# Schedule clock origin and resource-free times in the hybrid conv, attention and MoE kernel

A Trainium2 kernel in Tile, reviewed for correctness before it was run.

## The reference

~~~python
import numpy as np
import jax
import jax.numpy as jnp
def _softmax(x, axis=-1):
    return jax.nn.softmax(x, axis=axis)
def _gelu(x):
    return jax.nn.gelu(x, approximate=True)
def _silu(x):
    return jax.nn.silu(x)
def _sigmoid(x):
    return jax.nn.sigmoid(x)
def _layernorm(x, axis=-1, eps=1e-5):
    m = jnp.mean(x, axis=axis, keepdims=True)
    v = jnp.var(x, axis=axis, keepdims=True)
    return (x - m) / jnp.sqrt(v + eps)
def _scatter_add(tgt, idx, src, axis=0):
    return tgt.at[idx].add(src)
def _segment_sum(src, seg, n):
    return jax.ops.segment_sum(src, seg, n)
kernel_name = 'mk_conv_attn_hybrid_d2_conv_nchw384_d136e6'
def setup_inputs(seed: int = 0):
    np.random.seed(seed)
    _w = jnp.asarray
    def _rec_inputs():
        import jax
        import jax.numpy as jnp
        _gk = jax.random.key(seed)
        x = -0.001003 + 1 * jax.random.normal(jax.random.fold_in(_gk, 1), (4, 384, 32, 32), jnp.float32)
        return x
    x = _rec_inputs()
    def _L0_conv_setup():
        import jax, jax.numpy as jnp
        import numpy as np
        D_MODEL = 192
        D_STATE = 16
        SSM_RATIO = 2.0
        D_INNER = int(SSM_RATIO * D_MODEL)
        DT_RANK = int(np.ceil(D_MODEL / 16))
        K_GROUP = 4
        BATCH, HH, WW = (4, 32, 32)
        DT_MIN, DT_MAX = (0.001, 0.1)
        LN_EPS = 1e-05
        def _cross_scan(x):
            B, D, H, W = x.shape
            x0 = x.reshape(B, D, H * W)
            x1 = jnp.transpose(x, (0, 1, 3, 2)).reshape(B, D, H * W)
            return jnp.stack([x0, x1, x0[..., ::-1], x1[..., ::-1]], axis=1)
        def _cross_merge(ys, H, W):
            B, K, D, L = ys.shape
            y0 = ys[:, 0]
            y2 = ys[:, 2][..., ::-1]
            yt = ys[:, 1] + ys[:, 3][..., ::-1]
            yt = jnp.transpose(yt.reshape(B, D, W, H), (0, 1, 3, 2)).reshape(B, D, L)
            return y0 + y2 + yt
        def _selective_scan(u, dt, A, Bs, Cs):
            dt_l = jnp.moveaxis(dt, -1, 0)
            u_l = jnp.moveaxis(u, -1, 0)
            B_l = jnp.moveaxis(Bs, -1, 0)
            C_l = jnpp_move = jnp.moveaxis(Cs, -1, 0)
            def step(h, inp):
                dtt, ut, bt, ct = inp
                dA = jnp.exp(dtt[..., None] * A)
                h = h * dA + (dtt * ut)[..., None] * bt[:, :, None, :]
                y = jnp.einsum('bkdn,bkn->bkd', h, ct)
                return (h, y)
            h0 = jnp.zeros(u.shape[:3] + (A.shape[-1],), dtype=u.dtype)
            _, ys = jax.lax.scan(step, h0, (dt_l, u_l, B_l, C_l))
            return jnp.moveaxis(ys, 0, -1)
        key = jax.random.key(seed)
        ks = jax.random.split(key, 6)
        x = jax.random.normal(ks[0], (BATCH, D_INNER, HH, WW), dtype=jnp.float32)
        x_proj_weight = jax.random.normal(ks[1], (K_GROUP, DT_RANK + 2 * D_STATE, D_INNER), dtype=jnp.float32) * D_INNER ** (-0.5)
        dt_projs_weight = jax.random.normal(ks[2], (K_GROUP, D_INNER, DT_RANK), dtype=jnp.float32) * DT_RANK ** (-0.5)
        dt = jnp.exp(jax.random.uniform(ks[3], (K_GROUP, D_INNER)) * (np.log(DT_MAX) - np.log(DT_MIN)) + np.log(DT_MIN))
        dt = jnp.clip(dt, 0.0001, None)
        dt_projs_bias = dt + jnp.log(-jnp.expm1(-dt))
        A = jnp.tile(jnp.arange(1, D_STATE + 1, dtype=jnp.float32)[None, :], (K_GROUP * D_INNER, 1))
        A_logs = jnp.log(A)
        Ds = jnp.ones((K_GROUP * D_INNER,), dtype=jnp.float32)
        ln_weight = jnp.ones((D_INNER,), dtype=jnp.float32)
        ln_bias = jnp.zeros((D_INNER,), dtype=jnp.float32)
        return {'x': x, 'x_proj_weight': x_proj_weight, 'dt_projs_weight': dt_projs_weight, 'dt_projs_bias': dt_projs_bias, 'A_logs': A_logs, 'Ds': Ds, 'ln_weight': ln_weight, 'ln_bias': ln_bias}
    _L0_conv_all = _L0_conv_setup()
    _L0_conv_in = {k: v for k, v in _L0_conv_all.items() if k in ('x_proj_weight', 'dt_projs_weight', 'dt_projs_bias', 'A_logs', 'Ds', 'ln_weight', 'ln_bias', )}
    del _L0_conv_all
    def _L1_attn_setup():
        import jax, jax.numpy as jnp
        import numpy as np
        B, T, C = (16, 2048, 384)
        HEAD = 384
        key = jax.random.key(seed)
        kx, kq, kk, kv = jax.random.split(key, 4)
        s = 1.0 / np.sqrt(C)
        return {'x': jax.random.normal(kx, (B, T, C), dtype=jnp.float32), 'Wq': jax.random.normal(kq, (C, HEAD), dtype=jnp.float32) * s, 'Wk': jax.random.normal(kk, (C, HEAD), dtype=jnp.float32) * s, 'Wv': jax.random.normal(kv, (C, HEAD), dtype=jnp.float32) * s}
    _L1_attn_all = _L1_attn_setup()
    _L1_attn_in = {k: v for k, v in _L1_attn_all.items() if k in ('Wq', 'Wk', 'Wv', )}
    del _L1_attn_all
    def _L1_ffn_setup():
        import jax, jax.numpy as jnp
        import numpy as np
        NUM_EXPERTS = 4
        TOP_K = 2
        DIM = 384
        HID = 4 * DIM
        key = jax.random.key(seed)
        ks = jax.random.split(key, 5)
        B, S = (16, 2048)
        scale_in = 1.0 / np.sqrt(DIM)
        scale_hid = 1.0 / np.sqrt(HID)
        return {'x': jax.random.normal(ks[0], (B, S, DIM), dtype=jnp.float32), 'gate_w': jax.random.normal(ks[1], (DIM, NUM_EXPERTS), dtype=jnp.float32) * scale_in, 'gate_b': jnp.zeros((NUM_EXPERTS,), dtype=jnp.float32), 'w1': jax.random.normal(ks[2], (NUM_EXPERTS, DIM, HID), dtype=jnp.float32) * scale_in, 'b1': jnp.zeros((NUM_EXPERTS, HID), dtype=jnp.float32), 'w2': jax.random.normal(ks[3], (NUM_EXPERTS, HID, DIM), dtype=jnp.float32) * scale_hid, 'b2': jnp.zeros((NUM_EXPERTS, DIM), dtype=jnp.float32)}
    _L1_ffn_all = _L1_ffn_setup()
    _L1_ffn_in = {k: v for k, v in _L1_ffn_all.items() if k in ('gate_w', 'gate_b', 'w1', 'b1', 'w2', 'b2', )}
    del _L1_ffn_all
    return {
        "x": x,
        "L0_conv_x_proj_weight": _L0_conv_in["x_proj_weight"],
        "L0_conv_dt_projs_weight": _L0_conv_in["dt_projs_weight"],
        "L0_conv_dt_projs_bias": _L0_conv_in["dt_projs_bias"],
        "L0_conv_A_logs": _L0_conv_in["A_logs"],
        "L0_conv_Ds": _L0_conv_in["Ds"],
        "L0_conv_ln_weight": _L0_conv_in["ln_weight"],
        "L0_conv_ln_bias": _L0_conv_in["ln_bias"],
        "L1_attn_Wq": _L1_attn_in["Wq"],
        "L1_attn_Wk": _L1_attn_in["Wk"],
        "L1_attn_Wv": _L1_attn_in["Wv"],
        "L1_ffn_gate_w": _L1_ffn_in["gate_w"],
        "L1_ffn_gate_b": _L1_ffn_in["gate_b"],
        "L1_ffn_w1": _L1_ffn_in["w1"],
        "L1_ffn_b1": _L1_ffn_in["b1"],
        "L1_ffn_w2": _L1_ffn_in["w2"],
        "L1_ffn_b2": _L1_ffn_in["b2"],
    }
def reference(x, L0_conv_x_proj_weight, L0_conv_dt_projs_weight, L0_conv_dt_projs_bias, L0_conv_A_logs, L0_conv_Ds, L0_conv_ln_weight, L0_conv_ln_bias, L1_attn_Wq, L1_attn_Wk, L1_attn_Wv, L1_ffn_gate_w, L1_ffn_gate_b, L1_ffn_w1, L1_ffn_b1, L1_ffn_w2, L1_ffn_b2):
    import jax
    import jax.numpy as jnp
    def _L0_conv_ref(x, x_proj_weight, dt_projs_weight, dt_projs_bias, A_logs, Ds, ln_weight, ln_bias):
        import jax, jax.numpy as jnp
        import numpy as np
        D_MODEL = 192
        D_STATE = 16
        SSM_RATIO = 2.0
        D_INNER = int(SSM_RATIO * D_MODEL)
        DT_RANK = int(np.ceil(D_MODEL / 16))
        K_GROUP = 4
        BATCH, HH, WW = (4, 32, 32)
        DT_MIN, DT_MAX = (0.001, 0.1)
        LN_EPS = 1e-05
        def _cross_scan(x):
            B, D, H, W = x.shape
            x0 = x.reshape(B, D, H * W)
            x1 = jnp.transpose(x, (0, 1, 3, 2)).reshape(B, D, H * W)
            return jnp.stack([x0, x1, x0[..., ::-1], x1[..., ::-1]], axis=1)
        def _cross_merge(ys, H, W):
            B, K, D, L = ys.shape
            y0 = ys[:, 0]
            y2 = ys[:, 2][..., ::-1]
            yt = ys[:, 1] + ys[:, 3][..., ::-1]
            yt = jnp.transpose(yt.reshape(B, D, W, H), (0, 1, 3, 2)).reshape(B, D, L)
            return y0 + y2 + yt
        def _selective_scan(u, dt, A, Bs, Cs):
            dt_l = jnp.moveaxis(dt, -1, 0)
            u_l = jnp.moveaxis(u, -1, 0)
            B_l = jnp.moveaxis(Bs, -1, 0)
            C_l = jnpp_move = jnp.moveaxis(Cs, -1, 0)
            def step(h, inp):
                dtt, ut, bt, ct = inp
                dA = jnp.exp(dtt[..., None] * A)
                h = h * dA + (dtt * ut)[..., None] * bt[:, :, None, :]
                y = jnp.einsum('bkdn,bkn->bkd', h, ct)
                return (h, y)
            h0 = jnp.zeros(u.shape[:3] + (A.shape[-1],), dtype=u.dtype)
            _, ys = jax.lax.scan(step, h0, (dt_l, u_l, B_l, C_l))
            return jnp.moveaxis(ys, 0, -1)
        B, D, H, W = x.shape
        K = x_proj_weight.shape[0]
        N = D_STATE
        R = dt_projs_weight.shape[-1]
        L = H * W
        xs = _cross_scan(x)
        x_dbl = jnp.einsum('bkdl,kcd->bkcl', xs, x_proj_weight)
        dts, Bs, Cs = (x_dbl[:, :, :R], x_dbl[:, :, R:R + N], x_dbl[:, :, R + N:])
        dts = jnp.einsum('bkrl,kdr->bkdl', dts, dt_projs_weight)
        A = -jnp.exp(A_logs.astype(jnp.float32)).reshape(K, D, N)
        dt = jax.nn.softplus(dts.astype(jnp.float32) + dt_projs_bias.astype(jnp.float32)[None, :, :, None])
        u = xs.astype(jnp.float32)
        Bs = Bs.astype(jnp.float32)
        Cs = Cs.astype(jnp.float32)
        ys = _selective_scan(u, dt, A, Bs, Cs)
        ys = ys + Ds.astype(jnp.float32).reshape(K, D)[None, :, :, None] * u
        y = _cross_merge(ys, H, W).reshape(B, D, H, W)
        yc = jnp.transpose(y, (0, 2, 3, 1))
        mu = jnp.mean(yc, axis=-1, keepdims=True)
        var = jnp.mean((yc - mu) ** 2, axis=-1, keepdims=True)
        yc = (yc - mu) * jax.lax.rsqrt(var + LN_EPS) * ln_weight + ln_bias
        y = jnp.transpose(yc, (0, 3, 1, 2)).astype(x.dtype)
        return jax.nn.gelu(y, approximate=False)
    def _L1_attn_ref(x, Wq, Wk, Wv):
        import jax, jax.numpy as jnp
        import numpy as np
        B, T, C = (16, 2048, 384)
        HEAD = 384
        Bc, Tc, Cc = x.shape
        q = jnp.einsum('btc,ch->bth', x, Wq)
        k = jnp.einsum('btc,ch->bth', x, Wk)
        v = jnp.einsum('btc,ch->bth', x, Wv)
        scale = Cc ** (-0.5)
        wei = jnp.einsum('bth,bsh->bts', q, k) * scale
        causal = jnp.tril(jnp.ones((Tc, Tc), dtype=bool))
        wei = jnp.where(causal, wei, -jnp.inf)
        wei = jax.nn.softmax(wei, axis=-1)
        out = jnp.einsum('bts,bsh->bth', wei, v)
        return out
    def _L1_ffn_ref(x, gate_w, gate_b, w1, b1, w2, b2):
        import jax, jax.numpy as jnp
        import numpy as np
        NUM_EXPERTS = 4
        TOP_K = 2
        DIM = 384
        HID = 4 * DIM
        scores = jnp.einsum('bsd,de->bse', x, gate_w) + gate_b
        probs = jax.nn.softmax(scores, axis=-1)
        topk_vals, topk_idx = jax.lax.top_k(probs, TOP_K)
        mask = jnp.sum(jax.nn.one_hot(topk_idx, NUM_EXPERTS, dtype=probs.dtype), axis=-2)
        masked = probs * mask
        masked = masked / (jnp.sum(masked, axis=-1, keepdims=True) + 1e-09)
        h = jax.nn.gelu(jnp.einsum('bsd,edh->ebsh', x, w1) + b1[:, None, None, :], approximate=False)
        y = jnp.einsum('ebsh,ehd->ebsd', h, w2) + b2[:, None, None, :]
        out = jnp.einsum('bse,ebsd->bsd', masked, y)
        return out
    def _gn(v, G=32, eps=1e-5):
        B_, C_, H_, W_ = v.shape
        g = v.reshape(B_, G, C_ // G, H_, W_)
        m = jnp.mean(g, axis=(2, 3, 4), keepdims=True)
        s = jnp.var(g, axis=(2, 3, 4), keepdims=True)
        return ((g - m) / jnp.sqrt(s + eps)).reshape(v.shape)
    def _ln_c(v, eps=1e-6):
        m = jnp.mean(v, axis=1, keepdims=True)
        s = jnp.var(v, axis=1, keepdims=True)
        return (v - m) / jnp.sqrt(s + eps)
    def _ln_t(v, eps=1e-5):
        m = jnp.mean(v, axis=-1, keepdims=True)
        s = jnp.var(v, axis=-1, keepdims=True)
        return (v - m) / jnp.sqrt(s + eps)
    def _to_tokens(v):
        B_, C_, H_, W_ = v.shape
        return v.reshape(B_, C_, H_ * W_).transpose(0, 2, 1)
    def _from_tokens(t, like):
        B_, C_, H_, W_ = like.shape
        return t.transpose(0, 2, 1).reshape(B_, C_, H_, W_)
    x = x + _L0_conv_ref(_gn(x), L0_conv_x_proj_weight, L0_conv_dt_projs_weight, L0_conv_dt_projs_bias, L0_conv_A_logs, L0_conv_Ds, L0_conv_ln_weight, L0_conv_ln_bias)
    t = _to_tokens(x)
    t = t + _L1_attn_ref(_ln_t(t), L1_attn_Wq, L1_attn_Wk, L1_attn_Wv)
    t = t + _L1_ffn_ref(_ln_t(t), L1_ffn_gate_w, L1_ffn_gate_b, L1_ffn_w1, L1_ffn_b1, L1_ffn_w2, L1_ffn_b2)
    x = _from_tokens(t, x)
    return x
~~~

## The kernel before

This version produced NaN or inf:

~~~text
NonfiniteError: dts_0_2_191 has 131072 nan elements, 100%
~~~

~~~python
from contextlib import ExitStack
import concourse.bass as bass
import concourse.tile as tile
from concourse import mybir
from concourse.masks import make_identity
from concourse._compat import with_exitstack
F32 = mybir.dt.float32
AF = mybir.ActivationFunctionType
ALU = mybir.AluOpType
AX = mybir.AxisListType
PSUM = bass.MemoryType.PSUM
DRAM = bass.MemoryType.DRAM
P = 128
B = 4
C = 384
M = C // P
HW = 32
L = HW * HW
NH = L // 512
K = 4
N = 16
R = 12
E = 4
HID = 4 * C
NF = HID // P
BC0 = 32
XD = BC0 + 2 * N
NEG = -1.0e30
DJ = 32
NI = P // DJ
NQ = N // NI
NJ = P // DJ
NG = C // DJ
NGRP = 32
PAIRS = ((0, 2), (1, 3))
FH = NF // 2
TQ = 256
BANKS = 4
SLOTS = 7
PACE_A = 6.0
PACE_E = 3.9
@with_exitstack
def hybrid_kernel(
    ctx: ExitStack,
    tc: tile.TileContext,
    x: bass.AP,
    w_x: bass.AP,
    w_dt: bass.AP,
    dt_bias: bass.AP,
    a_logs: bass.AP,
    d_skip: bass.AP,
    ln_w: bass.AP,
    ln_b: bass.AP,
    wq: bass.AP,
    wk: bass.AP,
    wv: bass.AP,
    gate_w: bass.AP,
    gate_b: bass.AP,
    w1: bass.AP,
    b1: bass.AP,
    w2: bass.AP,
    b2: bass.AP,
    group: bass.AP,
    out: bass.AP,
):
    nc = tc.nc
    const = ctx.enter_context(tc.tile_pool(name="const", bufs=1))
    dram = ctx.enter_context(tc.tile_pool(name="dram", bufs=1, space=DRAM))
    scr = ctx.enter_context(tc.tile_pool(name="scr", bufs=1, space=DRAM))
    one = ctx.enter_context(tc.tile_pool(name="one", bufs=1))
    sm = ctx.enter_context(tc.tile_pool(name="sm", bufs=2))
    up = ctx.enter_context(tc.tile_pool(name="up", bufs=3))
    bcp = ctx.enter_context(tc.tile_pool(name="bcp", bufs=2))
    dtp = ctx.enter_context(tc.tile_pool(name="dtp", bufs=4))
    dap = ctx.enter_context(tc.tile_pool(name="dap", bufs=3))
    hp = ctx.enter_context(tc.tile_pool(name="hp", bufs=7))
    ap0 = ctx.enter_context(tc.tile_pool(name="ap0", bufs=1))
    htp = ctx.enter_context(tc.tile_pool(name="htp", bufs=2))
    slotp = ctx.enter_context(tc.tile_pool(name="slotp", bufs=1))
    ps_y = ctx.enter_context(tc.tile_pool(name="ps_y", bufs=1, space=PSUM))
    ps_b = ctx.enter_context(tc.tile_pool(name="ps_b", bufs=1, space=PSUM))
    ps_m = ctx.enter_context(tc.tile_pool(name="ps_m", bufs=1, space=PSUM))
    clock = [0]
    due = {}
    def defer(ticks, f):
        due.setdefault(clock[0] + ticks, []).append(f)
    class Shared:
        def __init__(self, n, make, rest):
            self.free = [(-99, i) for i in range(n)]
            self.make, self.rest, self.taken = make, rest, {}
        def ready(self, n=1):
            return len(self.free) >= n and self.free[n - 1][0] <= clock[0]
        def now(self, name, *shape):
            i = self.free.pop(0)[1]
            t = self.make(i, name, *shape)
            self.taken[name] = i
            return t
        def take(self, name, *shape):
            while not self.ready():
                yield "wait", 1
            return self.now(name, *shape)
        def give(self, *names):
            for name in names:
                self.free.append((clock[0] + self.rest, self.taken.pop(name)))
    banks = Shared(
        BANKS, lambda i, name: ps_m.tile([P, 512], F32, tag=f"pm{i}", name=name), 0
    )
    slots = Shared(
        SLOTS, lambda i, name, *shape: slotp.tile(list(shape), F32, tag=f"s{i}", name=name), 1
    )
    def bank(name):
        ps = banks.now(name)
        banks.give(name)
        return ps
    ident = const.tile([P, P], F32, tag="ident", name="ident")
    make_identity(nc, ident)
    mean_w = const.tile([P, P], F32, tag="mean_w", name="mean_w")
    nc.vector.memset(mean_w, 1.0 / C)
    eps = const.tile([P, 1], F32, tag="eps", name="eps")
    nc.vector.memset(eps, 1e-5)
    xn_d = [dram.tile([P, M, L], F32, tag=f"xn_{b}", name=f"xnd_{b}") for b in range(B)]
    t2_d = [dram.tile([P, M, L], F32, tag=f"t2_{b}", name=f"t2d_{b}") for b in range(B)]
    g_d = dram.tile([P, M, C], F32, tag="g", name="g_d")
    def load_image(b):
        u = [up.tile([P, L], F32, tag="u", name=f"x_{b}_{m}") for m in range(M)]
        for m in range(M):
            nc.sync.dma_start(u[m], x[b, m * P : (m + 1) * P, :])
        return u
    first_x = load_image(0)
    grp = ap0.tile([P, M, C], F32, tag="a0", name="grp")
    nc.scalar.dma_start(grp, group.rearrange("(c p) d -> p c d", p=P))
    wx = const.tile([P, M, 2, P], F32, tag="wx", name="wx")
    wdt = const.tile([P, C], F32, tag="wdt", name="wdt")
    for pair, ks in enumerate(PAIRS):
        for i, k in enumerate(ks):
            d0, r0 = 64 * pair + 32 * i, 64 - 64 * pair + 32 * i
            for o, w0 in ((d0, 0), (r0, BC0)):
                nc.scalar.dma_start(
                    wx[:, :, pair, o : o + 32],
                    w_x[:, k, w0 : w0 + 32].rearrange("(c p) j -> p c j", p=P),
                )
            nc.scalar.dma_start(wdt[d0 : d0 + R, :], w_dt[:, k, :])
    dtb = const.tile([P, K, M], F32, tag="dtb", name="dtb")
    nc.scalar.dma_start(dtb, dt_bias)
    lnw = const.tile([P, M], F32, tag="lnw", name="lnw")
    nc.scalar.dma_start(lnw, ln_w)
    lnb = const.tile([P, M], F32, tag="lnb", name="lnb")
    nc.scalar.dma_start(lnb, ln_b)
    dsk = const.tile([P, M, K], F32, tag="dsk", name="dsk")
    nc.scalar.dma_start(dsk, d_skip)
    dsum = const.tile([P, M], F32, tag="dsum", name="dsum")
    nc.vector.tensor_reduce(dsum, dsk, AX.X, ALU.add)
    gsel = const.tile([P, M, NGRP], F32, tag="gsel", name="gsel")
    nc.vector.tensor_copy(gsel, grp[:, :, :: C // NGRP])
    gback = const.tile([NGRP, C], F32, tag="gback", name="gback")
    pgb = bank("pgb")
    for m in range(M):
        nc.tensor.transpose(pgb[:NGRP, m * P : (m + 1) * P], gsel[:, m, :], ident)
    nc.scalar.activation(gback, pgb[:NGRP, :C], AF.Copy, scale=float(C // NGRP))
    a_raw = one.tile([P, K * NG, N], F32, tag="yb", name="a_raw")
    for i in range(NI):
        nc.scalar.dma_start(a_raw[i::NI], a_logs.rearrange("(g d) n -> d g n", d=DJ))
    nc.scalar.activation(a_raw, a_raw, AF.Exp)
    state_i = const.tile([P, NI], F32, tag="state_i", name="state_i")
    nc.vector.tensor_reduce(state_i, ident.rearrange("p (d i) -> p i d", i=NI), AX.X, ALU.add)
    nc.vector.tensor_scalar_mul(state_i, state_i, -1.0)
    a4 = const.tile([P, K * NG, NQ], F32, tag="a4", name="a4")
    nc.vector.memset(a4, 0.0)
    for i in range(NI):
        nc.vector.scalar_tensor_tensor(
            a4, a_raw.rearrange("p g (q i) -> p g q i", i=NI)[:, :, :, i],
            state_i[:, i : i + 1], a4, ALU.mult, ALU.add,
        )
    sel = const.tile([P, DJ], F32, tag="sel", name="sel")
    nc.vector.tensor_reduce(sel, ident.rearrange("p (d i) -> p d i", i=NI), AX.X, ALU.add)
    causal = const.tile([P, P], F32, tag="causal", name="causal")
    nc.gpsimd.memset(causal, 0.0)
    nc.gpsimd.affine_select(
        out=causal, in_=causal, compare_op=ALU.is_ge, fill=NEG, base=0,
        pattern=[[-1, P]], channel_multiplier=1,
    )
    scale = float(C) ** -0.5
    gw = const.tile([P, M, E], F32, tag="gw", name="gw")
    nc.scalar.dma_start(gw, gate_w.rearrange("(c p) e -> p c e", p=P))
    gb = const.tile([P, E], F32, tag="gb", name="gb")
    nc.scalar.dma_start(gb, gate_b.partition_broadcast(P))
    b1s = const.tile([P, E, NF], F32, tag="b1s", name="b1s")
    nc.scalar.dma_start(b1s, b1)
    b2s = const.tile([P, E, M], F32, tag="b2s", name="b2s")
    nc.scalar.dma_start(b2s, b2)
    def order(ins, after, how, reason):
        if after is not None:
            tc.add_manual_dep(
                ins.ins, after.ins.name,
                mybir.DependencyInfo(how, mybir.DependencyReason.DATA), reason=reason,
            )
    rows_d = {}
    dts_d = {}
    for b in range(B):
        for pair, ks in enumerate(PAIRS):
            rows_d[b, pair] = scr.tile(
                [2, 2, N, L], F32, tag=f"rows_{b}_{pair}", name=f"rows_{b}_{pair}"
            )
            for k in ks:
                dts_d[b, k] = scr.tile([2, C, L], F32, tag=f"dts_{b}_{k}", name=f"dts_{b}_{k}")
    def columns(v):
        return v.rearrange("p (h w) -> p w h", w=HW)
    def over_group(v, name):
        ps = yield from banks.take(f"gn_{name}")
        for c in range(M):
            nc.tensor.matmul(
                ps[:NGRP, :1], gsel[:, c, :], v[:, c : c + 1], start=(c == 0), stop=(c == M - 1)
            )
        yield "wait", 1
        g = sm.tile([NGRP, 1], F32, tag="gn_g", name=f"gn_g_{name}")
        nc.vector.tensor_copy(g, ps[:NGRP, :1])
        yield "wait", 1
        for m in range(M):
            nc.tensor.matmul(
                ps[:, 8 + m : 9 + m], gback[:, m * P : (m + 1) * P], g, start=True, stop=True
            )
        yield "wait", 1
        return ps[:, 8 : 8 + M]
    def groupnorm(b, u):
        st = sm.tile([P, M, NH, 6], F32, tag="gn_st", name=f"gn_st_{b}")
        mv = sm.tile([P, M, 2], F32, tag="gn_mv", name=f"gn_mv_{b}")
        for m in range(M):
            for h in range(NH):
                nc.vector.bn_stats(st[:, m, h, :], u[m][:, h * 512 : (h + 1) * 512])
            nc.vector.bn_aggr(mv[:, m, :], st[:, m].rearrange("p h s -> p (h s)"))
            yield "wait", 1
        mean_c = sm.tile([P, M], F32, tag="gn_mc", name=f"gn_mc_{b}")
        nc.vector.tensor_copy(mean_c, mv[:, :, 0])
        yield "wait", 1
        mean = sm.tile([P, M], F32, tag="gn_mean", name=f"gn_mean_{b}")
        ps = yield from over_group(mean_c, f"mean_{b}")
        nc.vector.tensor_copy(mean, ps)
        banks.give(f"gn_mean_{b}")
        dev = sm.tile([P, M], F32, tag="gn_dev", name=f"gn_dev_{b}")
        nc.vector.tensor_sub(dev, mean_c, mean)
        nc.vector.tensor_mul(dev, dev, dev)
        nc.vector.tensor_add(dev, dev, mv[:, :, 1])
        yield "wait", 1
        rstd = sm.tile([P, M], F32, tag="gn_rstd", name=f"gn_rstd_{b}")
        ps = yield from over_group(dev, f"var_{b}")
        nc.scalar.activation(rstd, ps, AF.Sqrt, bias=eps)
        banks.give(f"gn_var_{b}")
        yield "wait", 1
        nc.vector.reciprocal(rstd, rstd)
        for m in range(M):
            nc.vector.tensor_scalar(
                u[m], u[m], mean[:, m : m + 1], rstd[:, m : m + 1], ALU.subtract, ALU.mult
            )
            nc.sync.dma_start(xn_d[b][:, m, :], u[m])
            yield "wait", 1
    def project_x(b, pair, u, xd):
        name = f"bc_{b}_{pair}"
        bc = yield from slots.take(name, P, L)
        mine = slice(64 * pair, 64 * pair + 64)
        other = slice(64 - 64 * pair, 128 - 64 * pair)
        for h in range(NH):
            s = bass.ts(h, 512)
            ps = yield from banks.take(f"pxd_{b}_{pair}_{h}")
            for c in range(M):
                v = u[c][:, s]
                if pair == 1:
                    v = columns(u[c])[:, h * HW // 2 : (h + 1) * HW // 2, :]
                nc.tensor.matmul(ps, wx[:, c, pair, :], v, start=(c == 0), stop=(c == M - 1))
            yield "wait", 1
            nc.scalar.copy(xd[mine, s], ps[mine, :])
            nc.scalar.copy(bc[other, s], ps[other, :])
            banks.give(f"pxd_{b}_{pair}_{h}")
        yield "wait", 1
        nc.sync.dma_start(rows_d[b, pair].rearrange("k j n l -> (k j n) l"), bc[other, :])
        slots.give(name)
    def project_dt(b, pair, i, m, u, xd):
        k = PAIRS[pair][i]
        while not slots.ready(2):
            yield "wait", 1
        dt = slots.now(f"dt_{b}_{k}_{m}", P, L)
        du = slots.now(f"du_{b}_{k}_{m}", P, L)
        r = slice(64 * pair + 32 * i, 64 * pair + 32 * i + R)
        pss = []
        for h in range(NH):
            ps = yield from banks.take(f"pdt_{b}_{k}_{m}_{h}")
            nc.tensor.matmul(
                ps, wdt[r, m * P : (m + 1) * P], xd[r, bass.ts(h, 512)], start=True, stop=True
            )
            pss.append(ps)
        yield "wait", 1
        for h in range(NH):
            (nc.scalar.activation(dt[:, bass.ts(h, 512)], pss[h], AF.Exp, bias=dtb[:, k, m : m + 1]), nc.scalar.activation(dt[:, bass.ts(h, 512)], dt[:, bass.ts(h, 512)], AF.Ln, bias=1.0))
            banks.give(f"pdt_{b}_{k}_{m}_{h}")
        yield "wait", 1
        if pair == 0:
            nc.vector.tensor_mul(du, dt, u[m])
        else:
            nc.vector.tensor_tensor(
                du.rearrange("p (w h) -> p w h", h=HW), dt.rearrange("p (w h) -> p w h", h=HW),
                columns(u[m]), ALU.mult,
            )
        nc.sync.dma_start(dts_d[b, k][0, m * P : (m + 1) * P, :], dt)
        yield "wait", 1
        nc.sync.dma_start(dts_d[b, k][1, m * P : (m + 1) * P, :], du)
        slots.give(f"dt_{b}_{k}_{m}", f"du_{b}_{k}_{m}")
    EACH = NQ * NJ
    IMAGE = M * K * EACH
    def preparation(b):
        u = first_x if b == 0 else load_image(b)
        yield "wait", 3
        yield from groupnorm(b, u)
        xd = one.tile([P, L], F32, tag="xd", name=f"xd_{b}")
        for pair in range(2):
            yield from project_x(b, pair, u, xd)
        for m in range(M):
            for pair in range(2):
                for i in range(2):
                    yield from project_dt(b, pair, i, m, u, xd)
                    if b == 0 and m == 0 and pair == 0 and i == 0:
                        yield "start", 0
                    yield "wait", 0 if b == 0 and m == 0 else 6
    units = [
        dict(b=b, pair=pair, i=i, k=k, m=m, q=q, j=j, name=f"{b}_{m}_{k}_{q}_{j}")
        for b in range(B) for m in range(M) for pair in range(2)
        for i, k in enumerate(PAIRS[pair]) for q in range(NQ) for j in range(NJ)
    ]
    NU = len(units)
    spread = {}
    def spread_dt(n, which, tag):
        u = units[n]
        t = dtp.tile([P, L], F32, tag=tag, name=f"{tag}_{u['name']}")
        g = u["m"] * NJ + u["j"]
        src = dts_d[u["b"], u["k"]][which, g * DJ : (g + 1) * DJ, :]
        src = bass.AP(tensor=src.tensor, offset=src.offset, ap=[src.ap[0], [0, NI], src.ap[1]])
        nc.sync.dma_start(t, src)
        for q in range(NQ):
            spread[tag, n + q * NJ] = t
    def spread_bc(n):
        u = units[n]
        bc = bcp.tile([P, 2, L], F32, tag="bc", name=f"bc_{u['name']}")
        for j in range(2):
            src = rows_d[u["b"], u["pair"]][u["i"], j, u["q"] * NI : (u["q"] + 1) * NI, :]
            src = bass.AP(tensor=src.tensor, offset=src.offset, ap=[[0, DJ], *src.ap])
            nc.sync.dma_start(bc[:, j, :], src)
        for j in range(NJ):
            spread["bc", n + j] = bc
    def fetch(t):
        n = t + 5
        if 0 <= n < NU and n % EACH < NJ:
            spread_dt(n, 0, "dt4")
        n = t + 3
        if 0 <= n < NU and n % EACH < NJ:
            spread_dt(n, 1, "du4")
        if 0 <= n < NU and n % NJ == 0:
            spread_bc(n)
    def decay(n):
        u = units[n]
        u["da"] = dap.tile([P, L], F32, tag="da", name=f"da_{u['name']}")
        g = u["k"] * NG + u["m"] * NJ + u["j"]
        nc.scalar.activation(
            u["da"], spread["dt4", n], AF.Exp, scale=a4[:, g, u["q"] : u["q"] + 1]
        )
    def front(n):
        u = units[n]
        u["v"] = ps_b.tile([P, L], F32, tag="v", name=f"v_{u['name']}")
        return nc.vector.tensor_tensor(u["v"], spread["du4", n], spread["bc", n][:, 0, :], ALU.mult)
    def middle(n):
        u = units[n]
        step = -1 if u["i"] else 1
        u["h"] = hp.tile([P, L], F32, tag="h", name=f"h_{u['name']}")
        nc.vector.tensor_tensor_scan(
            u["h"][:, ::step], u["da"][:, ::step], u["v"][:, ::step], 0.0,
            op0=ALU.mult, op1=ALU.add,
        )
    def back(n, after):
        h = units[n]["h"]
        product = nc.gpsimd.tensor_tensor(h, h, spread["bc", n][:, 1, :], ALU.mult)
        order(product, after, mybir.DependencyClass.Sync, "beside a scan")
    ys = {}
    xes = {}
    def row(n):
        u = units[n]
        b, m = u["b"], u["m"]
        first = u["pair"] == 0 and u["i"] == 0 and u["q"] == 0
        last = u["pair"] == 1 and u["i"] == 1 and u["q"] == NQ - 1
        if first:
            ys[b, m] = ps_y.tile([P, L], F32, tag="y", name=f"y_{u['name']}")
        for half in range(NH):
            for jj in range(NJ):
                h = units[n - NJ + 1 + jj]["h"]
                y = ys[b, m][jj * DJ : (jj + 1) * DJ, bass.ts(half, 512)]
                if u["pair"] == 0:
                    h = h[:, bass.ts(half, 512)]
                else:
                    h = h.rearrange("p (w h) -> p h w", h=HW)
                    h = h[:, half * HW // 2 : (half + 1) * HW // 2, :]
                nc.tensor.matmul(
                    y, sel, h, start=first, stop=last, tile_position=(0, jj * DJ)
                )
        if last:
            defer(2, lambda: evict(b, m))
        elif u["pair"] == 1 and u["i"] == 1 and u["q"] == 0:
            side.append(skip(b, m))
    def skip(b, m):
        xe = yield from slots.take(f"xe_{b}_{m}", P, L)
        nc.sync.dma_start(xe, xn_d[b][:, m, :])
        xes[b, m] = xe
    ybs = {}
    held = []
    def evict(b, m):
        if m == 0:
            assert not held, f"tick {clock[0]}: the image before still needs the buffer"
            ybs[b] = one.tile([P, M, L], F32, tag="yb", name=f"yb_{b}")
        nc.vector.scalar_tensor_tensor(
            ybs[b][:, m, :], xes[b, m], dsum[:, m : m + 1], ys[b, m], ALU.mult, ALU.add
        )
        slots.give(f"xe_{b}_{m}")
        if m == M - 1:
            held.append(b)
            side.append(finish(b))
            waiting.append(behind(b))
    def layernorm(dst, src, name):
        width = dst.shape[2]
        n = width // 512
        mus = []
        for h in range(n):
            mu = yield from banks.take(f"mu_{name}_{h}")
            for c in range(M):
                nc.tensor.matmul(
                    mu, mean_w, src[:, c, bass.ts(h, 512)], start=(c == 0), stop=(c == M - 1)
                )
            mus.append(mu)
            yield "pe", 2.6
        yield "wait", 1
        for h in range(n):
            s = bass.ts(h, 512)
            nc.vector.tensor_tensor(
                dst[:, :, s], src[:, :, s], mus[h].unsqueeze(1).to_broadcast([P, M, 512]),
                ALU.subtract,
            )
            banks.give(f"mu_{name}_{h}")
        sqs = []
        for c in range(M):
            sq = yield from slots.take(f"sq_{name}_{c}", P, width)
            nc.scalar.activation(sq, dst[:, c, :], AF.Square)
            sqs.append(sq)
        yield "wait", 1
        var = yield from banks.take(f"var_{name}")
        for h in range(n):
            for c in range(M):
                for q in range(4):
                    o = h * 512 + q * P
                    nc.tensor.matmul(
                        var[32 * q : 32 * (q + 1), h * P : (h + 1) * P], mean_w[:, :32],
                        sqs[c][:, o : o + P], start=(c == 0), stop=(c == M - 1),
                        tile_position=(0, 32 * q),
                    )
            yield "pe", 1.0
        slots.give(*[f"sq_{name}_{c}" for c in range(M)])
        yield "wait", 1
        rs = sm.tile([P, n, P], F32, tag=f"rs{n}", name=f"rs_{name}")
        nc.scalar.activation(
            rs, var[:, : n * P].rearrange("p (h t) -> p h t", t=P), AF.Sqrt, bias=eps
        )
        banks.give(f"var_{name}")
        yield "wait", 1
        nc.vector.reciprocal(rs, rs)
        yield "wait", 1
        backs = []
        for h in range(n):
            spread_ = yield from banks.take(f"rb_{name}_{h}")
            for q in range(4):
                nc.tensor.matmul(
                    spread_[:, q * P : (q + 1) * P],
                    ident[:, 32 * q : 32 * q + 1].to_broadcast([P, P]), rs[:, h, :],
                    start=True, stop=True,
                )
            backs.append(spread_)
            yield "pe", 1.0
        yield "wait", 1
        for h in range(n):
            s = bass.ts(h, 512)
            nc.vector.tensor_tensor(
                dst[:, :, s], dst[:, :, s], backs[h].unsqueeze(1).to_broadcast([P, M, 512]),
                ALU.mult,
            )
            banks.give(f"rb_{name}_{h}")
    def fold():
        wt = []
        for j, w in enumerate((wq, wk)):
            raw = ap0.tile([P, M, C], F32, tag="a0", name=f"w_raw_{j}")
            nc.scalar.dma_start(raw, w.rearrange("(c p) d -> p c d", p=P))
            t = htp.tile([P, M, C], F32, tag="ht", name=f"w_t_{j}")
            for d in range(M):
                ps = bank(f"pwt_{j}_{d}")
                for c in range(M):
                    nc.tensor.transpose(
                        ps[:, c * P : (c + 1) * P], raw[:, c, d * P : (d + 1) * P], ident
                    )
                nc.scalar.copy(t[:, d, :], ps[:, :C])
            wt.append(t)
        g = ap0.tile([P, M, C], F32, tag="a0", name="g_s")
        for m in range(M):
            ps = bank(f"pg_{m}")
            for d in range(M):
                nc.tensor.matmul(
                    ps[:, :C], wt[0][:, d, m * P : (m + 1) * P], wt[1][:, d, :],
                    start=(d == 0), stop=(d == M - 1),
                )
            nc.scalar.copy(g[:, m, :], ps[:, :C])
        nc.sync.dma_start(g_d, g)
    finished = set()
    def finish(b):
        yb = ybs[b]
        yield from layernorm(yb, yb, f"l0_{b}")
        xrs = []
        for m in range(M):
            xr = yield from slots.take(f"xr_{b}_{m}", P, L)
            nc.sync.dma_start(xr, x[b, m * P : (m + 1) * P, :])
            xrs.append(xr)
        yield "wait", 1
        for m in range(M):
            nc.scalar.activation(
                yb[:, m, :], yb[:, m, :], AF.Gelu, bias=lnb[:, m : m + 1], scale=lnw[:, m : m + 1]
            )
            def add(m=m, xr=xrs[m]):
                nc.vector.tensor_add(yb[:, m, :], xr, yb[:, m, :])
                slots.give(f"xr_{b}_{m}")
                if m == M - 1:
                    finished.add(b)
            defer(2, add)
    def attention(b, yb, fx0):
        xn = ap0.tile([P, M, L], F32, tag="a0", name=f"axn_{b}")
        gw_ = []
        for name, w in ((f"wg_{b}", g_d), (f"wv_{b}", wv.rearrange("(c p) d -> p c d", p=P))):
            ta = yield from slots.take(f"{name}a", P, 2, C)
            nc.sync.dma_start(ta, w[:, :2, :])
            tb = yield from slots.take(f"{name}b", P, C)
            nc.sync.dma_start(tb, w[:, 2, :])
            gw_.append((ta[:, 0, :], ta[:, 1, :], tb))
        yield from layernorm(xn, yb, f"at_{b}")
        yield "wait", 1
        qt = htp.tile([P, M, L], F32, tag="ht", name=f"qt_{b}")
        vt = htp.tile([P, L // P, C], F32, tag="ht", name=f"vt_{b}")
        def copied(dst, ps, name):
            nc.scalar.copy(dst, ps)
            banks.give(name)
        for h in range(NH):
            for m in range(M):
                s = bass.ts(h, 512)
                name = f"pq_{b}_{m}_{h}"
                ps = yield from banks.take(name)
                for c in range(M):
                    nc.tensor.matmul(
                        ps, gw_[0][c][:, m * P : (m + 1) * P], xn[:, c, s],
                        start=(c == 0), stop=(c == M - 1),
                    )
                defer(1, lambda m=m, s=s, ps=ps, name=name: copied(qt[:, m, s], ps, name))
                yield "pe", 2.6
        slots.give(f"wg_{b}a", f"wg_{b}b")
        for i in range(L // P):
            name = f"pv_{b}_{i}"
            ps = yield from banks.take(name)
            for c in range(M):
                nc.tensor.matmul(
                    ps[:, :C], xn[:, c, i * P : (i + 1) * P], gw_[1][c],
                    start=(c == 0), stop=(c == M - 1),
                )
            defer(1, lambda i=i, ps=ps, name=name: copied(vt[:, i, :], ps[:, :C], name))
            yield "pe", 2.0
        slots.give(f"wv_{b}a", f"wv_{b}b")
        pts, prs = {}, {}
        def scores(i):
            ss = []
            for o in range(0, (i + 1) * P, 512):
                e = min((i + 1) * P, o + 512)
                ps = yield from banks.take(f"ss_{b}_{i}_{o}")
                for c in range(M):
                    nc.tensor.matmul(
                        ps[:, : e - o], qt[:, c, i * P : (i + 1) * P], xn[:, c, o:e],
                        start=(c == 0), stop=(c == M - 1),
                    )
                ss.append((o, e, ps[:, : e - o]))
                yield "pe", 2.6 * (e - o) / 512
            pr = prs[i] = yield from slots.take(f"pr_{b}_{i}", P, L)
            defer(1, lambda: softmax(i, ss, pr))
        def softmax(i, ss, pr):
            last = ss[-1][2]
            nc.vector.tensor_add(last[:, -P:], last[:, -P:], causal)
            nb = sm.tile([P, 4], F32, tag="nb", name=f"nb_{b}_{i}")
            for n, (o, e, ps) in enumerate(ss):
                nc.vector.tensor_reduce(nb[:, n : n + 1], ps, AX.X, ALU.max)
            if len(ss) == 2:
                nc.vector.tensor_tensor(nb[:, 0:1], nb[:, 0:1], nb[:, 1:2], ALU.max)
            nc.vector.tensor_scalar_mul(nb[:, 0:1], nb[:, 0:1], -scale)
            for n, (o, e, ps) in enumerate(ss):
                nc.scalar.activation(
                    pr[:, o:e], ps, AF.Exp, bias=nb[:, 0:1], scale=scale,
                    accum_out=nb[:, 2 + n : 3 + n],
                )
                banks.give(f"ss_{b}_{i}_{o}")
            defer(1, lambda: normalise(i, nb, len(ss)))
        def normalise(i, nb, n):
            wd = (i + 1) * P
            if n == 2:
                nc.vector.tensor_add(nb[:, 2:3], nb[:, 2:3], nb[:, 3:4])
            nc.vector.reciprocal(nb[:, 2:3], nb[:, 2:3])
            nc.scalar.activation(prs[i][:, :wd], prs[i][:, :wd], AF.Copy, scale=nb[:, 2:3])
        def turn(i):
            step, iq = divmod(i, 2)
            if iq == 0:
                pts[step] = []
                for j0 in range(0, i + 2, 4):
                    pt = yield from slots.take(f"pt_{b}_{step}_{j0}", P, 4, TQ)
                    pts[step].append(pt)
            for j0 in range(0, i + 1, 4):
                n = min(4, i + 1 - j0)
                name = f"tp_{b}_{i}_{j0}"
                tp = yield from banks.take(name)
                tp = tp.rearrange("p (j t) -> p j t", t=P)
                for j in range(n):
                    nc.tensor.transpose(
                        tp[:, j, :], prs[i][:, (j0 + j) * P : (j0 + j + 1) * P], ident
                    )
                defer(1, lambda a=j0 // 4, n=n, tp=tp, name=name: copied(
                    pts[step][a][:, :n, iq * P : (iq + 1) * P], tp[:, :n, :], name
                ))
                yield "pe", 0.25 * n
            slots.give(f"pr_{b}_{i}")
        def values(step):
            nj = 2 * step + 2
            s = bass.ts(step, TQ)
            pos, names = [], []
            for m in range(M):
                if m % 2 == 0:
                    names.append(f"po_{b}_{step}_{m}")
                    po = yield from banks.take(names[-1])
                pv = po[:, (m % 2) * TQ : (m % 2 + 1) * TQ]
                for j in range(nj):
                    o = max(0, j - 2 * step) * P
                    nc.tensor.matmul(
                        pv[:, o:], vt[:, j, m * P : (m + 1) * P], pts[step][j // 4][:, j % 4, o:],
                        start=(j == 0), stop=(j == nj - 1),
                    )
                pos.append(pv)
                yield "pe", 0.43 * nj
            slots.give(*[f"pt_{b}_{step}_{j0}" for j0 in range(0, nj, 4)])
            def add():
                for m in range(M):
                    nc.vector.tensor_add(yb[:, m, s], yb[:, m, s], pos[m])
                banks.give(*names)
                nc.sync.dma_start(t2_d[b][:, :, s], yb[:, :, s])
                if step == 1:
                    defer(1, lambda: side.append(ready(b, 0, fx0, yb[:, :, :512])))
                if step == L // TQ - 1:
                    held.clear()
            defer(1, add)
        NB = L // P
        yield "wait", 1
        for n in range(NB + 3):
            if n >= 2 and n - 2 < NB:
                yield from turn(n - 2)
            if n < NB:
                yield from scores(n)
            yield "wait", 2
            if n >= 3 and n % 2 == 1 and n - 3 < NB:
                yield from values((n - 3) // 2)
    def gates(b, h, xn):
        name = f"{b}_{h}"
        pg = yield from banks.take(f"pgate_{name}")
        for q in range(4):
            for c in range(M):
                nc.tensor.matmul(
                    pg[:, q * E : (q + 1) * E], xn[:, c, q * P : (q + 1) * P], gw[:, c, :],
                    start=(c == 0), stop=(c == M - 1),
                )
        yield "pe", 5.0
        yield "wait", 2
        sc = sm.tile([P, 4, E], F32, tag="sc", name=f"sc_{name}")
        nc.vector.tensor_tensor(
            sc, pg[:, : 4 * E].rearrange("p (q e) -> p q e", e=E),
            gb.unsqueeze(1).to_broadcast([P, 4, E]), ALU.add,
        )
        banks.give(f"pgate_{name}")
        def over(v):
            return v.unsqueeze(2).to_broadcast([P, 4, E])
        red = sm.tile([P, 4], F32, tag="red", name=f"red_{name}")
        nc.vector.tensor_reduce(red, sc, AX.X, ALU.max)
        nc.vector.tensor_tensor(sc, sc, over(red), ALU.subtract)
        yield "wait", 1
        nc.scalar.activation(sc, sc, AF.Exp)
        yield "wait", 1
        nc.vector.tensor_reduce(red, sc, AX.X, ALU.add)
        nc.vector.reciprocal(red, red)
        nc.vector.tensor_tensor(sc, sc, over(red), ALU.mult)
        cnt = sm.tile([P, 4, E], F32, tag="cnt", name=f"cnt_{name}")
        cmp = sm.tile([P, 4, E], F32, tag="cmp", name=f"cmp_{name}")
        nc.vector.memset(cnt, 0.0)
        for d in range(E):
            other = sc[:, :, d : d + 1]
            if d > 0:
                nc.vector.tensor_tensor(
                    cmp[:, :, :d], other.to_broadcast([P, 4, d]), sc[:, :, :d], ALU.is_gt
                )
                nc.vector.tensor_add(cnt[:, :, :d], cnt[:, :, :d], cmp[:, :, :d])
            if d < E - 1:
                nc.vector.tensor_tensor(
                    cmp[:, :, d + 1 :], other.to_broadcast([P, 4, E - 1 - d]),
                    sc[:, :, d + 1 :], ALU.is_ge,
                )
                nc.vector.tensor_add(cnt[:, :, d + 1 :], cnt[:, :, d + 1 :], cmp[:, :, d + 1 :])
            if d % 2:
                yield "wait", 1
        mk = sm.tile([P, 4, E], F32, tag="mk", name=f"mk_{name}")
        nc.vector.scalar_tensor_tensor(mk, cnt, 1.5, sc, ALU.is_lt, ALU.mult)
        nc.vector.tensor_reduce(red, mk, AX.X, ALU.add)
        nc.vector.tensor_scalar_add(red, red, 1e-9)
        nc.vector.reciprocal(red, red)
        nc.vector.tensor_tensor(mk, mk, over(red), ALU.mult)
        yield "wait", 1
        return mk
    mks = {}
    def ready(b, h, xn, src=None):
        if src is None:
            nc.sync.dma_start(xn, t2_d[b][:, :, bass.ts(h, 512)])
            src = xn
            yield "wait", 2
        yield from layernorm(xn, src, f"ff_{b}_{h}")
        yield "wait", 1
        mks[b, h] = yield from gates(b, h, xn)
    TWO = ((0, 0), (1, 0), (0, 1), (1, 1), (2, 0), (2, 1))
    def experts(b, h, acc, xn):
        nc.sync.dma_start(acc, t2_d[b][:, :, bass.ts(h, 512)])
        chunks = [(e, w, c) for e in range(E) for w in (1, 2) for c in range(6)]
        tiles = {}
        fetched = [0]
        def weights():
            e, w, c = chunks[fetched[0]]
            name = f"w_{b}_{h}_{fetched[0]}"
            if w == 1:
                t = slots.now(name, P, M, 2 * P)
                src = w1[e, :, c * 2 * P : (c + 1) * 2 * P].rearrange("(c p) f -> p c f", p=P)
            else:
                m, fh = TWO[c]
                t = slots.now(name, P, FH, P)
                src = w2[e, fh * FH * P : (fh + 1) * FH * P, m * P : (m + 1) * P].rearrange(
                    "(f p) d -> p f d", p=P
                )
            nc.sync.dma_start(t, src)
            tiles[fetched[0]] = t
            fetched[0] += 1
        def need(n):
            while fetched[0] <= n:
                while not slots.ready():
                    yield "wait", 1
                weights()
            while fetched[0] < min(n + 4, len(chunks)) and slots.ready():
                weights()
        yield from need(0)
        yield "wait", 1
        while (b, h) not in mks:
            yield from need(0)
            yield "wait", 1
        mk = mks[b, h]
        for e in range(E):
            name = f"{b}_{h}_{e}"
            hts = []
            def moved(ht, f, ps, bias, name):
                nc.scalar.activation(ht[:, f, :], ps, AF.Identity, bias=bias)
                banks.give(name)
            def gelu(ht):
                nc.scalar.activation(ht, ht, AF.Gelu)
            for fh in range(2):
                ht = htp.tile([P, FH, 512], F32, tag="ht", name=f"ht_{name}_{fh}")
                hts.append(ht)
                for f in range(FH):
                    n = e * 12 + fh * 3 + f // 2
                    yield from need(n)
                    ph = f"ph_{name}_{fh}_{f}"
                    ps = yield from banks.take(ph)
                    for c in range(M):
                        nc.tensor.matmul(
                            ps, tiles[n][:, c, (f % 2) * P : (f % 2 + 1) * P], xn[:, c, :],
                            start=(c == 0), stop=(c == M - 1),
                        )
                    if f % 2:
                        slots.give(f"w_{b}_{h}_{n}")
                    bias = b1s[:, e, fh * FH + f : fh * FH + f + 1]
                    defer(1, lambda ht=ht, f=f, ps=ps, bias=bias, ph=ph: moved(ht, f, ps, bias, ph))
                    yield "pe", 2.6
                defer(2, lambda ht=ht: gelu(ht))
            gone = clock[0] + 3
            pw = yield from banks.take(f"pw_{name}")
            for q in range(4):
                nc.tensor.matmul(
                    pw[:, q * P : (q + 1) * P], mk[:, q, e : e + 1].to_broadcast([P, P]), ident,
                    start=True, stop=True,
                )
            tw = one.tile([P, 512], F32, tag="tw", name=f"tw_{name}")
            def weight(tw=tw, pw=pw, name=name):
                nc.scalar.copy(tw, pw)
                banks.give(f"pw_{name}")
            defer(1, weight)
            yield "pe", 1.0
            pss = {}
            for c, (m, fh) in enumerate(TWO):
                n = e * 12 + 6 + c
                yield from need(n)
                fy = f"fy_{name}_{m}"
                if fh == 0:
                    pss[m] = yield from banks.take(fy)
                while fh == 1 and clock[0] < gone:
                    yield "wait", 1
                for f in range(FH):
                    nc.tensor.matmul(
                        pss[m], tiles[n][:, f, :], hts[fh][:, f, :],
                        start=(fh == 0 and f == 0), stop=(fh == 1 and f == FH - 1),
                    )
                slots.give(f"w_{b}_{h}_{n}")
                yield "pe", 5.1
                if fh == 1:
                    def out_(m=m, ps=pss[m], e=e, tw=tw, fy=fy):
                        nc.vector.scalar_tensor_tensor(
                            ps, ps, b2s[:, e, m : m + 1], tw, ALU.add, ALU.mult
                        )
                        nc.vector.tensor_add(acc[:, m, :], acc[:, m, :], ps)
                        banks.give(fy)
                    defer(2, out_)
        yield "wait", 3
        o = h * 512
        nc.sync.dma_start(out[b, :, o : o + 512].rearrange("(m p) l -> p m l", p=P), acc)
    pace = [PACE_E]
    def behind(b):
        while b not in finished:
            yield "wait", 1
        pace[0] = PACE_A
        fx0 = one.tile([P, M, 512], F32, tag="fx0", name=f"fx0_{b}")
        yield from attention(b, ybs[b], fx0)
        pace[0] = PACE_E
        both = ap0.tile([P, 2, M, 512], F32, tag="a0", name=f"fx1_{b}")
        side.append(ready(b, 1, both[:, 1]))
        for h, xn in enumerate((fx0, both[:, 1])):
            yield from experts(b, h, both[:, 0], xn)
    waiting = []
    until = {}
    side = []
    spare = [0.0]
    def step(g, budget):
        while budget > 0 and until.get(id(g), 0) <= clock[0]:
            try:
                what, n = next(g)
            except StopIteration:
                return None
            if what == "pe":
                budget -= n
            elif what == "start":
                started.append(1)
                break
            elif n > 0:
                until[id(g)] = clock[0] + n
        return budget
    def go_on():
        spare[0] = min(spare[0] + pace[0], pace[0])
        for g in side[:]:
            left = step(g, 1.0)
            if left is None:
                side.remove(g)
            else:
                spare[0] -= 1.0 - left
        while waiting and spare[0] > 0:
            left = step(waiting[0], spare[0])
            if left is None:
                waiting.pop(0)
                continue
            spare[0] = left
            break
    started = []
    preps = [preparation(b) for b in range(B)]
    while not started:
        step(preps[0], 1.0)
        clock[0] += 1
    until.clear()
    fold()
    with tc.manual_schedule():
        for t in range(-5, 0):
            fetch(t)
        clock[0] = -2
        decay(0)
        decay(1)
        t = 0
        while t < NU + 4 or waiting or side or due:
            clock[0] = t
            if t + 2 < NU:
                decay(t + 2)
            for f in due.pop(t, []):
                f()
            done = None
            if t < NU:
                done = front(t)
            if 1 <= t <= NU:
                back(t - 1, done)
            if t < NU:
                middle(t)
            if t >= 2 and t - 2 < NU and (t - 2) % NJ == NJ - 1:
                row(t - 2)
            fetch(t)
            if preps and t >= IMAGE * (B - 1 - len(preps)) + 24:
                if step(preps[0], 1.0) is None:
                    preps.pop(0)
            go_on()
            t += 1
            assert t < 2 * NU
def kernel(**inputs):
    import numpy as np
    import concourse.bacc as bacc
    from concourse.bass_utils import run_bass_kernel_spmd
    g = {n: np.asarray(v) for n, v in inputs.items()}
    f32 = np.float32
    def tiled(v):
        v = v.reshape(*v.shape[:-1], -1, P)
        return np.moveaxis(v, -1, 0)
    wx = np.zeros((C, K, XD), f32)
    proj = np.transpose(g["L0_conv_x_proj_weight"], (2, 0, 1))
    wx[:, :, :R] = proj[:, :, :R]
    wx[:, :, BC0:] = proj[:, :, R:]
    channel = np.arange(C) // (C // 32)
    group = np.where(channel[:, None] == channel[None, :], f32(32.0 / C), f32(0.0)).astype(f32)
    arrays = {
        "x": g["x"].reshape(B, C, L),
        "w_x": wx,
        "w_dt": np.transpose(g["L0_conv_dt_projs_weight"], (2, 0, 1)),
        "dt_bias": tiled(g["L0_conv_dt_projs_bias"]),
        "a_logs": g["L0_conv_A_logs"],
        "d_skip": np.transpose(tiled(g["L0_conv_Ds"].reshape(K, C)), (0, 2, 1)),
        "ln_w": tiled(g["L0_conv_ln_weight"]),
        "ln_b": tiled(g["L0_conv_ln_bias"]),
        "wq": g["L1_attn_Wq"],
        "wk": g["L1_attn_Wk"],
        "wv": g["L1_attn_Wv"],
        "gate_w": g["L1_ffn_gate_w"],
        "gate_b": g["L1_ffn_gate_b"],
        "w1": g["L1_ffn_w1"],
        "b1": tiled(g["L1_ffn_b1"]),
        "w2": g["L1_ffn_w2"],
        "b2": tiled(g["L1_ffn_b2"]),
        "group": group,
    }
    nc = bacc.Bacc("TRN2", target_bir_lowering=False, num_devices=1)
    in_map, args = {}, []
    for name, a in arrays.items():
        a = np.ascontiguousarray(a)
        in_map[f"in_{name}"] = a
        args.append(
            nc.dram_tensor(f"in_{name}", a.shape, mybir.dt.from_np(a.dtype), kind="ExternalInput").ap()
        )
    args.append(nc.dram_tensor("out_0", (B, C, L), F32, kind="ExternalOutput").ap())
    with tile.TileContext(nc) as tc:
        hybrid_kernel(tc, *args)
    r = run_bass_kernel_spmd(nc, [in_map], core_ids=[0])
    return r.results[0]["out_0"].reshape(B, C, HW, HW)
~~~

## The change

The kernel emits its instructions in ticks. Image 0 is prepared in a short phase before the main loop, and the main loop then restarts the tick counter near zero. The change starts the counter at -100, gives every bank and slot a free time of -100, and lets a generator that has not yet waited run from tick -100. Times recorded during the early phase then lie in the past when the main loop begins, so the rest of image 0's preparation goes on at once and its `dts_d` rows are written before `fetch` reads them.

~~~diff
--- before.py
+++ after.py
@@ -79,15 +79,15 @@
     slotp = ctx.enter_context(tc.tile_pool(name="slotp", bufs=1))
     ps_y = ctx.enter_context(tc.tile_pool(name="ps_y", bufs=1, space=PSUM))
     ps_b = ctx.enter_context(tc.tile_pool(name="ps_b", bufs=1, space=PSUM))
     ps_m = ctx.enter_context(tc.tile_pool(name="ps_m", bufs=1, space=PSUM))
-    clock = [0]
+    clock = [-100]
     due = {}
     def defer(ticks, f):
         due.setdefault(clock[0] + ticks, []).append(f)
     class Shared:
         def __init__(self, n, make, rest):
-            self.free = [(-99, i) for i in range(n)]
+            self.free = [(-100, i) for i in range(n)]
             self.make, self.rest, self.taken = make, rest, {}
         def ready(self, n=1):
             return len(self.free) >= n and self.free[n - 1][0] <= clock[0]
         def now(self, name, *shape):
@@ -845,9 +845,9 @@
     until = {}
     side = []
     spare = [0.0]
     def step(g, budget):
-        while budget > 0 and until.get(id(g), 0) <= clock[0]:
+        while budget > 0 and until.get(id(g), -100) <= clock[0]:
             try:
                 what, n = next(g)
             except StopIteration:
                 return None
@@ -878,9 +878,8 @@
     preps = [preparation(b) for b in range(B)]
     while not started:
         step(preps[0], 1.0)
         clock[0] += 1
-    until.clear()
     fold()
     with tc.manual_schedule():
         for t in range(-5, 0):
             fetch(t)
~~~

## The check

The check is the build for the chip, then a run in the instruction-level simulator with its race detector on. The run must end, and the outputs must be finite and agree with the reference within bounds. The ways it can end:

A. it passes
B. a data race: two accesses to the same memory (SBUF, PSUM or DRAM) that nothing orders, a PSUM bank conflict among them
C. a semaphore race: a wait that different increments can meet, or an increment or clear that is not ordered with a wait and can change what the wait sees
D. deadlock or hang: instructions wait on each other for ever, whether the build finds the cycle, the simulator stops, or the run times out
E. NaN or inf turns up in an output or on the way
F. wrong values: finite, but they differ from the reference by more than the check allows
G. a read of memory that was never written or still holds another tile's data, or an access out of bounds
H. the build refuses the kernel: no space, an operand or instruction that the hardware rules do not allow, or a check of the builder such as low-precision accumulation
I. the chip stops the program with an error

## The review, before the run

**The earlier NaN.** 131072 elements is one `spread_dt` read: 32 rows, repeated 4 times, by 1024. The early phase ended at clock 28. The nine `bank()` calls in `fold()` then stamped all four banks free at 28, and the main loop restarted at 0. `banks.take("pdt_0_2_0_0")` therefore waited until t=28. With `EACH` = 16, `fetch` reads `dts_d[0,2]` at t=11 (`n = t + 5` = 16). `manual_schedule` keeps emission order, so that read found unwritten DRAM.

**Early phase after the change.**
- Groupnorm starts at -97, `project_x` at -82, and the first `project_dt` at -76.
- "start" comes at -73 and the counter stops at -72, well short of -2.
- `fold` stamps the banks -72, and the slots are stamped -72 at the latest. Everything is ready at t=0.
- The largest `until` entry is about -73, so dropping `until.clear()` changes nothing.
- `defer` is not called before the main loop, so no key in `due` is stranded at a negative tick.
- A reused `id(g)` inherits only a time that has already passed.

**`dts_d` writes against reads, image 0.** Each `project_dt` takes three ticks.

| m, k | last write | first read |
|---|---|---|
| 0, 2 | t=3 | t=11 |
| 0, 1 | t=6 | t=27 |
| 0, 3 | t=9 | t=43 |
| 1, 0 | t=12 | t=59 |
| 1, 2 | t=21 | t=75 |

Later entries come every 9 ticks against reads every 16. `rows_d` for both pairs is written before "start".

**Later images.** Image 1 is prepared from t=82, with `project_dt` x at 106+9x against reads at 187+16x. Image 2 starts at 216, giving about 240+9x against 379+16x. Image 3 has the same offset. For images 2 and 3, contention would have to cost over 130 ticks to lose.

**Rotating buffers.**
- `dt4` for unit 16 is fetched at t=11; the old tile's last use is `decay(12)` at t=10.
- `du4` is refetched at t=13, after `front(12)`.
- `bc` for unit 8 comes at t=5, after `back(3)` at t=4.
- `h` has 7 slots: unit 7 reuses unit 0's, which `row(3)` finished with at t=5.
- `y` is evicted at 64k+3 and restarted at 64k+5.
- `u` is reloaded at 82, after its last use at about 74.

**PSUM.** The pools use 2+2+4 = 8 banks. `row` opens each bank and quadrant once with `start=first`. In `layernorm`, `gates` and `values`, groups sharing a bank and quadrant run one after another, so a start clears only the bits of finished groups. The interleaved expert sums for m=0 and m=1 hold separate banks. Tile orders accesses by different engines to one bank.

**Deferred work.** `normalise` runs two ticks after its scores, and `turn` at least four. Both `gelu` calls come before their matmuls, the second through `gone = clock[0] + 3`. Outside `bank()`, every `give` follows the last emitted use of its tile. The last `t2_d` write is emitted before `attention` returns, because n=10 still waits two ticks.

**Uninitialised reads.** `pts` columns are skipped by `o = max(0, j - 2 * step) * P` exactly where nothing was copied. `wdt` and `xd` are read only in written rows.

**Numerics.** The G = Wq·Wkᵀ fold, causal mask, tie-aware top-2 count, biased variances, both epsilons, Ds sum and reversed or transposed directions match the reference. All data is fp32. A near-tie in the gate could flip a token, but that is rare.

**Least trust: `assert not held` and `xes[b, m]`.** Image 1's first `evict` is at t=259. Attention for image 0 starts at 210, reaches its score loop near 227, and should clear `held` around 257. Image 2's preparation now overlaps it from 216, and the seven slots are crowded near 245. The earlier build passed these assertions with image 3's preparation at the same offset (408 against 216) beside attention for image 1. `skip` is stepped ahead of attention and has 14 ticks. A miss here would stop the build.

Everything after about tick 11 was never simulated in the failing version, which leaves some general risk.

Chances: A 79%, B 3%, C 1%, D 3%, E 3%, F 4%, G 2%, H 4%, I 1%.

Forecast: A

## The result

The version passed the check.

## Why

The fault that the change addresses can be counted out. `dts_0_2_191` holds 131072 elements, which is 32 rows × 4 copies × 1024: the size of one `spread_dt` read.

**Before.**
- The early phase advanced the counter from 0 to 28.
- `fold()` then made nine `bank()` calls over four banks. `banks.give(name)` stamps `clock[0] + self.rest` with a rest of 0, so every bank became free at 28.
- The main loop restarted at t=0, and `self.free[n - 1][0] <= clock[0]` was false until t=28.
- `project_dt` for k=2 stayed in `banks.take`.
- Unit 16 is the first with k=2. `fetch` has `n = t + 5`, so it read `dts_d[0, 2]` at t=11. No write to those rows had been emitted, so there was nothing to wait for.

The earlier NaN agrees with this count.

**After.**
- Groupnorm starts at -97, `project_x` at -82 and `project_dt` at -76. "start" comes at -73, and the counter stops at -72.
- The bank stamps are then -72. The slot stamps are at most -72, since slots rest one tick. Nothing recorded early lies ahead of t=0.
- The second `project_dt` emits its writes to `dts_d[0, 2]` at t=2 and t=3.
- `fetch` reads `dt4` at t=11 and `du4` at t=13, so the order is now write, then read. Tile can order the two DMAs through the DRAM tile.
- The next pairs of last write and first read are 6 and 27, 9 and 43, 12 and 59, and 21 and 75. Later entries are written every 9 ticks and read every 16, so the margin grows within an image.

**Parts of the change.**
- The new default in `until.get(id(g), -100)` is needed. With 0, `step` would have refused the generator for 100 ticks. The early phase would then have run from 0 to 28 again, with the same late stamps. That half-change was not run.
- `until.clear()` could go because the largest entry is about -73.
- The `-99` stamps would also have served by count: the first `banks.take` is at -93 and the first slot is taken at -82. This too was not run.

**Other slips that could break it.**
- An early phase longer than about 100 ticks would push the stamps past zero again. By count, bank stamps past t=8 would put the `dts_d[0, 2]` write after its read.
- A `defer` call in that phase would leave a negative key that `due.pop(t, [])` never reaches. `while ... or due` would then run into `assert t < 2 * NU`. Neither `groupnorm`, `project_x`, `project_dt` nor `fold` calls `defer`.

**The moved overlap.** Image 0's preparation now ends at 81 and image 1's starts at 82. Image 2's may start from 216, beside attention for image 0. The pass shows that `assert not held` and the lookup `xes[b, m]` succeeded each time `evict` reached them.

**What the evidence does not settle.**
- How many ticks `assert not held` had to spare is not shown.
- The numerical distance from the bounds is not shown.
- That `manual_schedule` keeps emission order is inferred from the code.

## On a chip

The Trainium skill (ScalarE: Activation LUTs) gives measured errors, on inputs in [1, 2), for `exp` of up to 165 ULP and for `sqrt` of up to 58 ULP, so a near-tie in the gate could pick another expert on a chip than in the reference. The Trainium skill (PSUM — Partial Sum Buffer) says that a start that clears another group's bits raises no error, so the grouping rests on the code and on the simulator's written-bits. Speed on a chip is shown by nothing here.

## The review in hindsight

The forecast of A was right. The deciding step was to explain the old NaN in ticks before judging the change: nine `bank()` calls in `fold()` "then stamped all four banks free at 28", while the read came at t=11. With that mechanism fixed, the same count with the new origin gave a write at t=3 for the same rows. The review also closed the removal of `until.clear()` and the lack of early `defer` calls with code.

One argument was weaker than it reads. For `assert not held` it put the clearing of `held` "around 257" against an `evict` at 259. That is a margin of two ticks, from an estimate. It then leaned on the earlier build, which "passed these assertions with image 3's preparation at the same offset". That matches only the offset of the preparation. `waiting` is a queue, so when attention for image 1 began also depended on when `behind(0)` ended, and the review did not count that. The pass shows the assertion held, not that the comparison was sound. Naming it as the place of least trust was fair.

## What to carry to other kernels

When a schedule written in Python restarts its tick counter, list everything that stores an absolute tick: free times, wake times, deferred keys and defaults for missing entries. Check each against the new origin. A time left in the future silently delays a producer, and a reader on a fixed tick can then run before any write has been emitted, in which case no dependency exists to hold it back. If the old failure has a size, match it to one read and count that read's tick and its writer's tick before and after the change.
